# A change to a kernel

A Trainium2 kernel in Tile. Each change is traced through the code before it is run; then its result is given, and at the end why.

## The inputs

From the reference program:

~~~python
kernel_name = 'mk_adj_ffn_d2_adj_256_067d38'
~~~

The reference program's inputs, by name, type and shape:

~~~text
x: float32 [64, 256, 256]
adj: int32 [256, 256]
L0_gnn_W: float32 [256, 256]
L0_gnn_a: float32 [128]
L0_ffn_weight: float32 [256, 256]
L0_ffn_bias: float32 [256]
L1_gnn_W: float32 [256, 256]
L1_gnn_a: float32 [512, 1]
L1_ffn_router_w: float32 [8, 256]
L1_ffn_w1: float32 [8, 256, 256]
L1_ffn_b1: float32 [8, 256]
L1_ffn_w2: float32 [8, 256, 256]
L1_ffn_b2: float32 [8, 256]
~~~

## The kernel

This version passes the check below.

~~~python
import heapq
from contextlib import ExitStack
import concourse.bass as bass
import concourse.tile as tile
from concourse import mybir
from concourse._compat import with_exitstack
from concourse.masks import make_identity
F32 = mybir.dt.float32
I32 = mybir.dt.int32
AF = mybir.ActivationFunctionType
ALU = mybir.AluOpType
AX = mybir.AxisListType
P = 128
SLOT_ENGINES = [mybir.EngineType.SP, mybir.EngineType.PE, mybir.EngineType.DVE]
SYNC = mybir.DependencyQuery.ANY_SYNC
AFTER = mybir.DependencyInfo(mybir.DependencyClass.Sync, mybir.DependencyReason.DATA)
def rows_to_all(ap: bass.AP, n: int) -> bass.AP:
    return bass.AP(tensor=ap.tensor, offset=ap.offset, ap=[[0, P], [1, n]])
@with_exitstack
def kernel_body(
    ctx: ExitStack,
    tc: tile.TileContext,
    x: bass.AP,
    adj: bass.AP,
    w0: bass.AP,
    a0: bass.AP,
    wf: bass.AP,
    bf: bass.AP,
    w1g: bass.AP,
    a1g: bass.AP,
    router: bass.AP,
    w1: bass.AP,
    b1: bass.AP,
    w2: bass.AP,
    b2: bass.AP,
    out: bass.AP,
):
    nc = tc.nc
    B, N, D = x.shape
    E = router.shape[0]
    H = 4
    HD = D // H
    KT = D // P
    NT = N // P
    EPS = 1e-5
    SLOPE0, SLOPE1 = 0.2, 0.01
    CHUNKS = (4,) * 12 + (2,) * 6 + (1, 1)
    ROUTED = sum(CHUNKS)
    DENSE = B - ROUTED
    assert DENSE > 0
    NTC = max(CHUNKS) * NT
    PAIR = 2 * P
    CAP = ROUTED * NT * P // PAIR + 1
    ROW = D + 4
    TICKS = 3
    const = ctx.enter_context(tc.tile_pool(name="const", bufs=1))
    io = ctx.enter_context(tc.tile_pool(name="io", bufs=2))
    work = ctx.enter_context(tc.tile_pool(name="work", bufs=2))
    small = ctx.enter_context(tc.tile_pool(name="small", bufs=4))
    keep = ctx.enter_context(tc.tile_pool(name="keep", bufs=1))
    psum = ctx.enter_context(tc.tile_pool(name="psum", bufs=2, space=bass.MemoryType.PSUM))
    def bank(name, shape):
        t = psum.tile([P, 2 * D], F32, tag="bank", name=name, bufs=8)
        n = 1
        for s in shape:
            n *= s
        t = t[:, :n]
        if len(shape) == 2:
            t = t.rearrange("p (a b) -> p a b", a=shape[0])
        elif len(shape) == 3:
            t = t.rearrange("p (a b c) -> p a b c", a=shape[0], b=shape[1])
        return t
    x_rows = x.rearrange("b n d -> (b n) d")
    out_rows = out.rearrange("b n d -> (b n) d")
    def load_batch(b):
        t = io.tile([P, NT, D], F32, tag="xin", name=f"xin_{b}", bufs=6)
        nc.sync.dma_start(
            out=t, in_=x_rows[b * N : (b + 1) * N, :].rearrange("(t p) d -> p t d", p=P)
        )
        return t
    def load_blocks(b):
        t = io.tile([P, N // S, KT * S], F32, tag="xblk", name=f"xblk_{b}", bufs=3)
        for g in range(P // S):
            nc.sync.dma_start(
                out=t[g * S : (g + 1) * S],
                in_=x[b].rearrange("(c q) (g f) -> g q c f", q=S, g=P // S)[g],
            )
        return t
    S = 32
    def turned(dst, blocks):
        nc.vector.transpose(
            dst.rearrange("p k (c q) -> p k c q", q=S),
            blocks.rearrange("p c (a k) -> p k c a", k=KT),
        )
        return dst
    def by_block(ap):
        return ap.rearrange("p (a k) -> p k a", k=KT)
    AHEAD, BLOCKS_AHEAD = 3, 2
    ident = const.tile([P, P], F32, tag="ident", name="ident")
    make_identity(nc, ident)
    ones = const.tile([P, P], F32, tag="ones", name="ones")
    nc.vector.memset(ones, 1.0)
    mean_w = const.tile([P, P], F32, tag="mean_w", name="mean_w")
    nc.vector.memset(mean_w, 1.0 / D)
    mhalf = const.tile([P, 2 * NT], F32, tag="mhalf", name="mhalf")
    nc.vector.memset(mhalf, -0.5)
    masks = [
        const.tile([P, NT, N], F32, tag=f"mask{layer}", name=f"mask{layer}") for layer in range(2)
    ]
    def fill_mask(layer, op):
        mf = work.tile([P, NT, N], F32, tag="xT", name=f"maskf{layer}", bufs=4)
        nc.vector.tensor_scalar(mf, adj_i, 0.0, None, op0=op)
        yield 90
        pm = bank("pm", [NT, N])
        for t in range(NT):
            for j in range(NT):
                nc.tensor.transpose(
                    pm[:, j, t * P : (t + 1) * P], mf[:, t, j * P : (j + 1) * P], ident
                )
        nc.scalar.copy(masks[layer], pm)
    def center(w, cols):
        pc = bank("pc", [cols])
        for k in range(KT):
            nc.tensor.matmul(pc, mean_w, w[:, k, :], start=(k == 0), stop=(k == KT - 1))
        yield 90
        for k in range(KT):
            nc.vector.tensor_sub(w[:, k, :], w[:, k, :], pc)
    def gnn_weights(w, a, heads, slope, name):
        rows = lambda w, k: (
            w.rearrange("(p k) o -> k p o", k=KT) if heads > 1
            else w.rearrange("(k p) o -> k p o", k=KT)
        )[k]
        d = D // heads
        wx = const.tile([P, KT, heads, d + 3], F32, tag=name, name=name)
        for k in range(KT):
            nc.sync.dma_start(
                out=wx[:, k, :, :d],
                in_=rows(w, k).rearrange("p (h d) -> p h d", h=heads),
            )
        av = work.tile([P, 2, d], F32, tag="e" if heads > 1 else "x2", name=name + "_a",
            bufs=1 if heads > 1 else 4)
        nc.scalar.dma_start(out=av.rearrange("p s d -> p (s d)"), in_=rows_to_all(a, 2 * d))
        flat = wx.rearrange("p k h c -> p k (h c)")
        return flat, lambda: score_columns(wx, av, heads, slope, name)
    def score_columns(wx, av, heads, slope, name):
        d = D // heads
        flat = wx.rearrange("p k h c -> p k (h c)")
        nc.vector.tensor_scalar(av[:, 0, :], av[:, 0, :], 1.0 - slope, None, op0=ALU.mult)
        prods = []
        for k in range(KT):
            eng = nc.vector if heads > 1 and k == 0 else nc.gpsimd
            prod = work.tile(
                [P, 2, heads, d], F32, tag=("hp", "x1", "rel", "base")[k + (0 if heads > 1 else KT)],
                name=f"{name}_p{k}", bufs=2 if heads == 1 and k else 1,
            )
            for i, part in enumerate((1, 0)):
                eng.tensor_tensor(
                    prod[:, i], wx[:, k, :, :d],
                    av[:, part : part + 1, :].to_broadcast([P, heads, d]), ALU.mult,
                )
            prods.append(prod)
        yield 90
        for k, prod in enumerate(prods):
            nc.vector.tensor_reduce(
                wx[:, k, :, d : d + 2].rearrange("p h c -> p c h"), prod, AX.X, ALU.add
            )
        for k in range(KT):
            nc.vector.tensor_scalar(
                wx[:, k, :, d + 2 : d + 3], wx[:, k, :, d : d + 1], slope - 1.0, None,
                op0=ALU.mult,
            )
        yield 90
        yield from center(flat, heads * (d + 3))
    wx0, prepare0 = gnn_weights(w0, a0, H, SLOPE0, "wx0")
    adj_i = io.tile([P, NT, N], adj.dtype, tag="xr", name="adj_i", bufs=5)
    nc.scalar.dma_start(out=adj_i, in_=adj.rearrange("(t p) j -> p t j", p=P))
    xblk = {0: load_blocks(0)}
    xin = {0: load_batch(0)}
    for _ in prepare0():
        pass
    warm = small.tile([P, 1], F32, tag="warm", name="warm", bufs=1)
    nc.scalar.activation(warm, ones[:, :1], AF.Exp)
    for _ in fill_mask(0, ALU.is_gt):
        pass
    wx1, prepare1 = gnn_weights(w1g, a1g, 1, SLOPE1, "wx1")
    wf_in = work.tile([P, KT, D], F32, tag="xT", name="wf_in", bufs=4)
    xblk.update({b: load_blocks(b) for b in range(1, BLOCKS_AHEAD)})
    xin.update({b: load_batch(b) for b in range(1, AHEAD)})
    nc.scalar.dma_start(out=wf_in, in_=wf.rearrange("(t p) i -> p t i", p=P))
    wfT = const.tile([P, KT, D], F32, tag="wfT", name="wfT")
    bias_f = const.tile([P, D], F32, tag="bias_f", name="bias_f")
    nc.scalar.dma_start(out=bias_f, in_=rows_to_all(bf, D))
    def prepare_f():
        pw = bank("pw", [KT, D])
        for t in range(KT):
            for k in range(KT):
                nc.tensor.transpose(
                    pw[:, k, t * P : (t + 1) * P], wf_in[:, t, k * P : (k + 1) * P], ident
                )
        yield 5
        nc.scalar.copy(wfT, pw)
        yield 90
        yield from center(wfT, D)
        nc.vector.tensor_scalar(bias_f, bias_f, -1.0, None, op0=ALU.add)
    r_in = work.tile([E, D], F32, tag="base", name="r_in")
    nc.scalar.dma_start(out=r_in, in_=router)
    rT = const.tile([P, KT, E], F32, tag="rT", name="rT")
    def prepare_r():
        pr = bank("pr", [KT, E])
        for k in range(KT):
            nc.tensor.transpose(pr[:, k, :], by_block(r_in)[:, k], ident[:E, :E])
        nc.vector.tensor_copy(rT, pr)
    C_B1, WROW = KT * D, KT * D + 64
    WBUFS, XBUFS, YBUFS = 7, 5, 9
    wpack = tc.dram_tile([E, P, WROW], F32, name="wpack")
    w2s = const.tile([P, E, KT * D], F32, tag="w2s", name="w2s")
    b2s = const.tile([P, E, D], F32, tag="b2s", name="b2s")
    def pack_expert(e):
        wt = io.tile([P, WROW], F32, tag="we", name=f"wt_{e}", bufs=WBUFS)
        nc.vector.memset(wt[:, C_B1:], 0.0)
        nc.sync.dma_start(
            out=wt[:, :C_B1].rearrange("p (k f) -> p k f", k=KT),
            in_=w1[e].rearrange("(p k) f -> p k f", p=P),
        )
        nc.sync.dma_start(
            out=wt[:, C_B1 : C_B1 + KT], in_=b1[e].rearrange("(t p) -> p t", p=P)
        )
        nc.sync.dma_start(
            out=w2s[:, e, :].rearrange("p (k f) -> p k f", k=KT),
            in_=w2[e].rearrange("(k p) f -> p k f", p=P),
        )
        nc.sync.dma_start(out=b2s[:, e, :], in_=rows_to_all(b2[e], D))
        yield 90
        nc.sync.dma_start(out=wpack[e], in_=wt)
    xs_d = tc.dram_tile([(E * CAP + 1) * PAIR, ROW], F32, name="xs")
    fill = const.tile([P, 2, ROW], F32, tag="fill", name="fill")
    nc.gpsimd.memset(fill, 0.0)
    nc.gpsimd.iota(
        fill[:, :, D : D + 1].bitcast(I32), pattern=[[1, 2], [1, 1]], base=(B - 1) * N,
        channel_multiplier=2,
    )
    nc.vector.memset(fill[:, :, D + 1 : D + 2], -1.0)
    based = []
    def fill_spare():
        nc.sync.dma_start(
            out=xs_d[E * CAP * PAIR :, :].rearrange("(p t) c -> p t c", t=2), in_=fill
        )
        d = nc.sync.dma_start(
            out=out_rows[(B - 1) * N :, :].rearrange("(p t) c -> p t c", t=2), in_=fill[:, :, :D]
        )
        tc.add_to_no_dep_group("out", d.ins)
        based.append(d.ins)
        yield 90
    def once(work):
        work()
        return
        yield
    setup = [
        prepare_f, prepare1, lambda: fill_mask(1, ALU.not_equal), lambda: once(prepare_r)
    ]
    setup += [lambda e=e: pack_expert(e) for e in range(E)] + [fill_spare]
    tri = const.tile([P, P], F32, tag="tri", name="tri")
    nc.gpsimd.memset(tri, 0.0)
    nc.gpsimd.affine_select(
        out=tri, in_=tri, pattern=[[1, P]], base=0, channel_multiplier=-1,
        compare_op=ALU.is_gt, fill=-1.0,
    )
    def iota(shape, pattern, base, by_partition, name):
        t = const.tile([P] + shape, F32, tag=name, name=name)
        nc.gpsimd.iota(
            t, pattern=pattern, base=base, channel_multiplier=by_partition,
            allow_small_or_imprecise_dtypes=True,
        )
        return t
    JOBS = 2 * E
    em8 = iota([E], [[1, E]], -E, 0, "em8")
    jrow = iota([JOBS], [[1, JOBS]], 0, 0, "jrow")
    region = iota([E], [[CAP, E]], 0, 0, "region")
    scan_mask = const.tile([P, E, NTC], F32, tag="scan_mask", name="scan_mask")
    nc.vector.memset(scan_mask, 1.0)
    nc.vector.memset(scan_mask[:, :, 0:1], 0.0)
    half_done = []
    def norm_stats(src):
        stats = small.tile([P, NT, 6], F32, tag="stats", name="stats")
        if half_done:
            mv, rstd = half_done[0]
            at = NT
        else:
            mv = small.tile([P, 2 * NT, 2], F32, tag="mv", name="mv", bufs=4)
            rstd = small.tile([P, 2 * NT], F32, tag="rstd", name="rstd", bufs=5)
            half_done.append((mv, rstd))
            at = 0
        for t in range(NT):
            nc.vector.bn_stats(stats[:, t, :], src[:, t, :])
            nc.vector.bn_aggr(mv[:, at + t, :], stats[:, t, :])
        if at:
            finish_norms(2 * NT)
        return mv[:, at : at + NT, :], rstd[:, at : at + NT]
    def finish_norms(n):
        mv, rstd = half_done.pop()
        nc.gpsimd.tensor_scalar_add(rstd[:, :n], mv[:, :n, 1], EPS)
        nc.gpsimd.tensor_tensor(rstd[:, :n], rstd[:, :n], mhalf[:, :n], ALU.pow)
    def transposed(src, tag="xT", bufs=4, blocks=False):
        pt = bank("pt", [KT, N])
        for t in range(NT):
            for k in range(KT):
                nc.tensor.transpose(
                    pt[:, k, t * P : (t + 1) * P],
                    by_block(src[:, t, :])[:, k] if blocks else src[:, t, k * P : (k + 1) * P],
                    ident,
                )
        dst = work.tile([P, KT, N], F32, tag=tag, name="xT", bufs=bufs)
        nc.scalar.copy(dst, pt)
        return dst
    def projected(xT, wx, heads, rstd):
        d = D // heads
        pqs = []
        for t in range(NT):
            pq = bank("pq", [heads, d + 3])
            for k in range(KT):
                nc.tensor.matmul(
                    pq.rearrange("p h c -> p (h c)"), xT[:, k, t * P : (t + 1) * P], wx[:, k, :],
                    start=(k == 0), stop=(k == KT - 1),
                )
            pqs.append(pq)
        q = work.tile([P, NT, heads, d + 3], F32, tag=f"q{heads}", name="q",
                       bufs=3 if heads > 1 else 2)
        for t, pq in enumerate(pqs):
            nc.scalar.activation(
                q[:, t, :, d:], pq[:, :, d:], AF.Exp, scale=rstd[:, t : t + 1]
            )
        return q, pqs
    def scaled(q, pqs, heads, rstd):
        d = D // heads
        for t, pq in enumerate(pqs):
            nc.vector.scalar_tensor_tensor(
                q[:, t, :, :d], pq[:, :, :d], rstd[:, t : t + 1],
                q[:, t, :, d : d + 1].to_broadcast([P, heads, d]), op0=ALU.mult, op1=ALU.mult,
            )
    q1s = []
    for i in range(2):
        t = keep.tile([P, NT, D + 1], F32, tag=f"q1_{i}", name=f"q1_{i}")
        nc.gpsimd.memset(t[:, :, D:], 1.0)
        q1s.append(t)
    def projected1(xT, rstd, b):
        q = q1s[b % 2]
        pqs = []
        for t in range(NT):
            pq = bank("pq", [D + 3])
            for k in range(KT):
                nc.tensor.matmul(
                    pq, xT[:, k, t * P : (t + 1) * P], wx1[:, k, :],
                    start=(k == 0), stop=(k == KT - 1),
                )
            pqs.append(pq)
        ex = small.tile([P, NT, 3], F32, tag="ex1", name="ex1")
        for t, pq in enumerate(pqs):
            nc.scalar.activation(ex[:, t, :], pq[:, D:], AF.Exp, scale=rstd[:, t : t + 1])
            nc.scalar.activation(
                q[:, t, :D], pq[:, :D], AF.Copy, scale=rstd[:, t : t + 1]
            )
        me = work.tile([P, NT, N], F32, tag="me", name="me", bufs=1)
        for j in range(NT):
            nc.scalar.activation(me[:, j, :], masks[1][:, j, :], AF.Copy, scale=ex[:, j, 0:1])
        return q, ex, me
    def scores1(ex, me):
        pd = bank("pd", [N])
        for t in range(NT):
            nc.tensor.transpose(
                pd[:, t * P : (t + 1) * P], ex[:, t, 1:2].to_broadcast([P, P]), ident
            )
        z = work.tile([P, NT, N], F32, tag="z", name="z", bufs=6)
        for j in range(NT):
            nc.vector.scalar_tensor_tensor(
                z[:, j, :], pd, ex[:, j, 2:3], me[:, j, :], op0=ALU.max, op1=ALU.mult
            )
        return z
    def scores(q, heads, hs, mask, probs):
        d = D // heads
        pd = bank("pd", [len(hs), N])
        for i, h in enumerate(hs):
            for t in range(NT):
                nc.tensor.transpose(
                    pd[:, i, t * P : (t + 1) * P],
                    q[:, t, h, d + 1 : d + 2].to_broadcast([P, P]), ident,
                )
        for i, h in enumerate(hs):
            z = work.tile([P, NT, N], F32, tag="z", name="z", bufs=6)
            for j in range(NT):
                nc.vector.scalar_tensor_tensor(
                    z[:, j, :], pd[:, i, :], q[:, j, h, d + 2 : d + 3], mask[:, j, :],
                    op0=ALU.max, op1=ALU.mult,
                )
            probs.append(z)
    def attended(q, heads, probs):
        d = D // heads
        pvs = []
        for t in range(NT):
            pv = bank("pv", [heads, d + 1])
            for h, z in enumerate(probs):
                for j in range(NT):
                    nc.tensor.matmul(
                        pv[:, h, :], z[:, j, t * P : (t + 1) * P], q[:, j, h, : d + 1],
                        start=(j == 0), stop=(j == NT - 1),
                    )
            pvs.append(pv)
        rinv = small.tile([P, NT, heads], F32, tag=f"rinv{heads}", name="rinv")
        for t, pv in enumerate(pvs):
            nc.vector.reciprocal(rinv[:, t, :, None], pv[:, :, d : d + 1])
        return pvs, rinv
    def batch_layers(b, c0, xng, lg):
        xb = xblk.pop(b)
        if b + BLOCKS_AHEAD < B:
            xblk[b + BLOCKS_AHEAD] = load_blocks(b + BLOCKS_AHEAD)
        xT = turned(work.tile([P, KT, N], F32, tag="xT", name="xT", bufs=4), xb)
        yield 40
        x0 = xin.pop(b)
        if b + AHEAD < B:
            xin[b + AHEAD] = load_batch(b + AHEAD)
        _, rstd = norm_stats(x0)
        yield 20
        q, pqs = projected(xT, wx0, H, rstd)
        yield -28
        scaled(q, pqs, H, rstd)
        yield 10
        probs = []
        scores(q, H, range(0, 2), masks[0], probs)
        yield 10
        scores(q, H, range(2, 4), masks[0], probs)
        yield 50
        pvs, rinv = attended(q, H, probs)
        hp = work.tile([P, NT, D], F32, tag="hp", name="hp", bufs=1)
        early = b < EARLY
        for t, pv in enumerate(pvs):
            if early:
                for h in range(H):
                    nc.scalar.activation(
                        hp[:, t, h * HD : (h + 1) * HD], pv[:, h, :HD], AF.Copy,
                        scale=rinv[:, t, h : h + 1],
                    )
                continue
            nc.vector.tensor_tensor(
                hp[:, t, :].rearrange("p (h d) -> p h d", h=H), pv[:, :, :HD],
                rinv[:, t, :, None].to_broadcast([P, H, HD]), ALU.mult,
            )
        yield 5
        ex = work.tile([P, NT, D], F32, tag="e", name="e", bufs=1)
        nc.scalar.activation(ex, hp, AF.Exp)
        x1 = work.tile([P, NT, D], F32, tag="x1", name="x1", bufs=1)
        nc.vector.scalar_tensor_tensor(x1, hp, 0.0, x0, op0=ALU.max, op1=ALU.add)
        nc.vector.scalar_tensor_tensor(x1, ex, 1.0, x1, op0=ALU.min, op1=ALU.add)
        x1b = work.tile([P, NT, D], F32, tag="x1b", name="x1b", bufs=1)
        eng = nc.gpsimd if early else nc.vector
        eng.tensor_add(x1b, x1, bias_f[:, None, :].to_broadcast([P, NT, D]))
        yield 30
        _, rstd = norm_stats(x1)
        xT = transposed(x1)
        yield 70
        pf = bank("pf", [NT, D])
        for t in range(NT):
            for k in range(KT):
                nc.tensor.matmul(
                    pf[:, t, :], xT[:, k, t * P : (t + 1) * P], wfT[:, k, :],
                    start=(k == 0), stop=(k == KT - 1),
                )
        x2 = work.tile([P, NT, D], F32, tag="x2", name="x2", bufs=4)
        for t in range(NT):
            nc.vector.scalar_tensor_tensor(
                x2[:, t, :], pf[:, t, :], rstd[:, t : t + 1], x1b[:, t, :],
                op0=ALU.mult, op1=ALU.add,
            )
        _, rstd = norm_stats(x2)
        yield 60
        xT = transposed(x2)
        yield 20
        q, ex, me = projected1(xT, rstd, b)
        yield 25
        z = scores1(ex, me)
        yield 40
        pvs, rinv = attended(q[:, :, None, :], 1, [z])
        yield 5
        rel = work.tile([P, NT, D], F32, tag="rel", name="rel", bufs=1)
        for t, pv in enumerate(pvs):
            nc.scalar.activation(
                rel[:, t, :], pv[:, 0, :D], AF.Relu, scale=rinv[:, t, :]
            )
        yield 60
        nc.vector.tensor_add(x2, x2, rel)
        mv, rstd = norm_stats(x2)
        yield 15
        by = small.tile([P, 2, NT], F32, tag="by", name="by")
        nc.vector.scalar_tensor_tensor(
            by[:, 0], mv[:, :, 0], -1.0, rstd, op0=ALU.mult, op1=ALU.mult
        )
        nc.vector.tensor_scalar(by[:, 1], rstd, 1.0, None, op0=ALU.add)
        yield 50
        xe = keep.tile([P, NT, ROW], F32, tag="xng", name="xng", bufs=XNG)
        dense = b >= ROUTED
        base = work.tile([P, NT, D], F32, tag="dbase" if dense else "base", name="base")
        for t in range(NT):
            nc.scalar.activation(
                xe[:, t, :D], x2[:, t, :], AF.Identity, bias=by[:, 0, t : t + 1],
                scale=rstd[:, t : t + 1],
            )
        for t in range(NT):
            nc.scalar.activation(
                base[:, t, :], x2[:, t, :], AF.Identity, bias=by[:, 0, t : t + 1],
                scale=by[:, 1, t : t + 1],
            )
        nc.gpsimd.iota(
            xe[:, :, D : D + 1].bitcast(I32), pattern=[[P, NT], [1, 1]], base=b * N,
            channel_multiplier=1,
        )
        xng.append(xe)
        yield 55
        if not dense:
            d = nc.sync.dma_start(
                out=out_rows[b * N : (b + 1) * N, :].rearrange("(t p) d -> p t d", p=P), in_=base
            )
            tc.declare_no_dep(
                d.ins, query=SYNC, group="out", reason="no row is added to before its chunk has been sent"
            )
            tc.add_to_no_dep_group("out", d.ins)
            based.append(d.ins)
            nc.sync.nop()
        xT = transposed(xe[:, :, :D], *(("xTd", DENSE) if dense else ()), blocks=True)
        yield 45 if early else 35
        pl = bank("pl", [NT, E])
        for t in range(NT):
            for k in range(KT):
                nc.tensor.matmul(
                    pl[:, t, :], xT[:, k, t * P : (t + 1) * P], rT[:, k, :],
                    start=(k == 0), stop=(k == KT - 1),
                )
        nc.vector.tensor_copy(lg[:, c0 : c0 + NT, :], pl)
        if dense:
            dense_batch[b] = dict(base=base, xT=xT)
    XNG = 8
    EARLY = 16
    dense_batch = {}
    def whole(out, in_):
        big = 1.5 * 2.0**23
        nc.vector.tensor_scalar(out, in_, big, None, op0=ALU.add)
        nc.vector.tensor_scalar(out, out, -big, None, op0=ALU.add)
    def chunk_tile(shape, name, c, bufs=2, dt=F32):
        return keep.tile([P] + shape, dt, tag=name, name=f"{name}_{c}", bufs=bufs)
    def top_two(c, nt, lg, first):
        rt = lambda shape, name: chunk_tile(shape, name, c)
        vec, tt = nc.vector, nc.vector.tensor_tensor
        emb = em8[:, None, :].to_broadcast([P, nt, E])
        ohs, tops, lcur = rt([2, nt, E], "ohs"), [], lg
        for k in range(2):
            top = rt([nt], f"top{k}")
            vec.tensor_reduce(top, lcur, AX.X, ALU.max)
            eq = rt([nt, E], "eq")
            tt(eq, lcur, top[:, :, None].to_broadcast([P, nt, E]), ALU.is_equal)
            tt(eq, eq, emb, ALU.mult)
            least = rt([nt], "least") if k else first
            vec.tensor_reduce(least, eq, AX.X, ALU.min)
            oh = ohs[:, k]
            tt(oh, emb, least[:, :, None].to_broadcast([P, nt, E]), ALU.is_equal)
            if k == 0:
                lcur = rt([nt, E], "l2")
                vec.scalar_tensor_tensor(lcur, oh, -3.0e38, lg, op0=ALU.mult, op1=ALU.add)
            tops.append(top)
        ed = rt([nt], "ed")
        tt(ed, tops[1], tops[0], ALU.subtract)
        return ohs, ed
    def two_weights(less, second, ed):
        nc.vector.tensor_scalar(less, ed, 1.0, None, op0=ALU.add)
        nc.vector.reciprocal(less, less)
        nc.vector.tensor_tensor(second, ed, less, ALU.mult)
        nc.vector.tensor_tensor(less, less, second, ALU.subtract)
    rows = [keep.tile([P, E], F32, tag="rows", name="rows")]
    nc.vector.tensor_scalar(rows[0], region, float(PAIR), None, op0=ALU.mult)
    used = keep.tile([P, E], F32, tag="used", name="used")
    nc.vector.tensor_copy(used, region)
    shift = keep.tile([P, E + 1], F32, tag="shift", name="shift")
    nc.vector.memset(shift, float(E * CAP))
    def allot(c, n, last):
        rt = lambda shape, name, bufs=2, dt=F32: chunk_tile(shape, name, c, bufs, dt)
        vec, tt = nc.vector, nc.vector.tensor_tensor
        full = rt([E], "full")
        vec.tensor_scalar(
            full, rows[0], 1.0 / PAIR, ((PAIR - 1.0 if last else 0.0) - (PAIR - 1.0) / 2) / PAIR,
            op0=ALU.mult, op1=ALU.add,
        )
        whole(full, full)
        wait = rt([E], "wait")
        tt(wait, full, used, ALU.subtract)
        ends = rt([E], "ends")
        vec.tensor_tensor_scan(ends, ones[:, :E], wait, 0.0, ALU.mult, ALU.add)
        start = rt([E], "start")
        tt(start, ends, wait, ALU.subtract)
        tt(shift[:, :E], used, start, ALU.subtract)
        took = rt([E], "took")
        vec.tensor_scalar(took, start, -1.0, float(n), op0=ALU.mult, op1=ALU.add)
        vec.scalar_tensor_tensor(took, took, 0.0, wait, op0=ALU.max, op1=ALU.min)
        tt(used, used, took, ALU.add)
        step = rt([E], "step")
        tt(step, shift[:, 1:], shift[:, :E], ALU.subtract)
        yield
        past = rt([n, E], "past")
        tt(
            past, ends[:, None, :].to_broadcast([P, n, E]),
            jrow[:, :n, None].to_broadcast([P, n, E]), ALU.is_le,
        )
        ef = rt([n], "ef", 8)
        vec.tensor_reduce(ef, past, AX.X, ALU.add)
        ids = rt([2, n], "ids", 8, I32)
        vec.tensor_scalar(ids[:, 0], ef, float(E - 1), None, op0=ALU.min)
        vec.tensor_scalar(ef, ef, float(E - 1), float(-E), op0=ALU.min, op1=ALU.add)
        tt(past, past, step[:, None, :].to_broadcast([P, n, E]), ALU.mult)
        pair_of = rt([n], "pair_of")
        vec.tensor_reduce(pair_of, past, AX.X, ALU.add)
        vec.scalar_tensor_tensor(
            pair_of, pair_of, shift[:, 0:1], jrow[:, :n], op0=ALU.add, op1=ALU.add
        )
        vec.tensor_scalar(ids[:, 1], pair_of, float(E * CAP), None, op0=ALU.min)
        yield ids, ef
    WHY = "counts of at most E (E - 1 at most), and a pair of the regions or the spare one"
    GROUP = 8
    def expert_pair(j, n, ids, ef, regs, needs):
        i = j % GROUP
        upto = min(j + GROUP, n)
        if i == 0:
            _, regs["e"] = nc.values_load_multi_w_load_instructions(
                ids[0:1, 0, j:upto], engines=[mybir.EngineType.SP], min_val=0, max_val=E - 1,
                skip_runtime_bounds_check_because=WHY,
            )
            _, regs["t"] = nc.values_load_multi_w_load_instructions(
                ids[0:1, 1, j:upto], engines=[mybir.EngineType.SP], min_val=0, max_val=E * CAP,
                skip_runtime_bounds_check_because=WHY,
            )
        e_sp, t_sp = regs["e"][i], regs["t"][i]
        xr = io.tile([P, PAIR // S, KT * S], F32, tag="xr", name="xr", bufs=XBUFS)
        loads = [
            nc.sync.dma_start(
                out=xr[g * S : (g + 1) * S],
                in_=xs_d.rearrange("(t c q) f -> t q c f", c=PAIR // S, q=S)[
                    bass.ds(t_sp, 1), :, :, g * KT * S : (g + 1) * KT * S
                ].rearrange("t q c f -> (t q) c f"),
            )
            for g in range(P // S)
        ]
        xt = small.tile([P, 2, ROW - D], F32, tag="xt", name="xt", bufs=14)
        loads.append(
            nc.sync.dma_start(
                out=xt,
                in_=xs_d.rearrange("(t k p) c -> t p k c", p=P, k=2)[
                    bass.ds(t_sp, 1), :, :, D:
                ].rearrange("t p k c -> (t p) k c"),
            )
        )
        for load in loads:
            tc.add_to_no_dep_group("rows", load.ins)
            for name in needs:
                tc.add_manual_dep(
                    load.ins, name, AFTER, reason="any sent row may lie in the pair"
                )
        yield 90
        we = io.tile([P, WROW], F32, tag="we", name="we", bufs=WBUFS)
        nc.sync.dma_start(
            out=we, in_=wpack[bass.ds(e_sp, 1), :, :].rearrange("e p c -> (e p) c")
        )
        yield 95 if more else 75
        xT = turned(work.tile([P, KT, PAIR], F32, tag="sT", name="sT", bufs=3), xr)
        w = small.tile([P, 2], F32, tag="w", name="w", bufs=12)
        yield 30
        yield 30
        hT = hidden(xT, we)
        yield -65
        nc.vector.scalar_tensor_tensor(
            w[:, :, None], xt[:, :, 1:2], ef[:, j : j + 1], xt[:, :, 2:3],
            op0=ALU.is_equal, op1=ALU.mult,
        )
        nc.vector.tensor_tensor(w[:, :, None], w[:, :, None], xt[:, :, 3:4], ALU.add)
        yield 80
        if i == 0:
            _, regs["x"] = nc.values_load_multi_w_load_instructions(
                ids[0:1, 0, j:upto], engines=[mybir.EngineType.PE, mybir.EngineType.DVE],
                min_val=0, max_val=E - 1, skip_runtime_bounds_check_because=WHY,
            )
        y = result(hT, bass.ds(regs["x"][i], 1))
        yield 2
        for t in range(2):
            nc.scalar.activation(y[:, t, :], y[:, t, :], AF.Copy, scale=w[:, t : t + 1])
        scatters.append((y, xt))
    def hidden(xT, we):
        ph = bank("ph", [KT, PAIR])
        for f in range(KT):
            for k in range(KT):
                nc.tensor.matmul(
                    ph[:, f, :], we[:, k * D + f * P : k * D + (f + 1) * P], xT[:, k, :],
                    start=(k == 0), stop=(k == KT - 1),
                )
        hT = work.tile([P, KT, PAIR], F32, tag="hT", name="hT", bufs=5)
        for f in range(KT):
            nc.scalar.activation(
                hT[:, f, :], ph[:, f, :], AF.Gelu, bias=we[:, C_B1 + f : C_B1 + f + 1]
            )
        return hT
    def product(hT, e):
        py = bank("py", [2, D])
        for t in range(2):
            for f in range(KT):
                nc.tensor.matmul(
                    py[:, t, :], hT[:, f, t * P : (t + 1) * P],
                    w2s[:, e, f * D : (f + 1) * D].rearrange("p e c -> p (e c)"),
                    start=(f == 0), stop=(f == KT - 1),
                )
        return py
    def result(hT, e):
        py = product(hT, e)
        y = io.tile([P, 2, D], F32, tag="y", name="y", bufs=YBUFS)
        nc.vector.tensor_add(y, py, b2s[:, e, :].to_broadcast([P, 2, D]))
        return y
    scatters, added = [], []
    def scatter():
        y, xt = scatters.pop(0)
        before = added[-2:] + based
        based.clear()
        for t in range(2):
            d = nc.gpsimd.indirect_dma_start(
                out=out_rows, out_offset=bass.IndirectOffsetOnAxis(
                    ap=xt[:, t, 0:1].bitcast(I32), axis=0
                ),
                in_=y[:, t, :], in_offset=None, compute_op=ALU.add,
            )
            nc.gpsimd.nop()
            tc.declare_no_dep(
                d.ins, query=SYNC, group="out", keep=before,
                reason="the rows of a pair are all different",
            )
            for ins in before:
                tc.add_manual_dep(d.ins, ins.name, AFTER, reason="added to before")
            tc.add_to_no_dep_group("out", d.ins)
            added.append(d.ins)
    def dense_expert(e):
        yield 90
        we = io.tile([P, WROW], F32, tag="we", name="we", bufs=WBUFS)
        nc.sync.dma_start(out=we, in_=wpack[e])
        yield 40
        for b in range(ROUTED, B):
            own = dense_batch[b]
            yield 35
            hT = hidden(own["xT"], we)
            yield -85
            py = product(hT, slice(e, e + 1))
            for t in range(NT):
                for add in (py[:, t, :], b2s[:, e, :]):
                    nc.vector.scalar_tensor_tensor(
                        own["base"][:, t, :], add, own["w"][:, t, e : e + 1],
                        own["base"][:, t, :], op0=ALU.mult, op1=ALU.add,
                    )
            if e == E - 1:
                begin(store_dense(b), 99)
    def store_dense(b):
        own = dense_batch[b]
        yield 99
        while b == B - 1 and (scatters or len(added) < 2 * PAIRS):
            yield 99
        d = nc.sync.dma_start(
            out=out_rows[b * N : (b + 1) * N, :].rearrange("(t p) d -> p t d", p=P),
            in_=own["base"],
        )
        before = added[-2:] + based if b == B - 1 else []
        tc.declare_no_dep(
            d.ins, query=SYNC, group="out", keep=before,
            reason="no row is added to here, or every add is in their chain",
        )
        for ins in before:
            tc.add_manual_dep(d.ins, ins.name, AFTER, reason="filling rows were added here")
        tc.add_to_no_dep_group("out", d.ins)
        nc.sync.nop()
    active = []
    waiting, dense_jobs = [], []
    sent = []
    def begin(job, rank):
        active.append([rank, len(order), job])
        order.append(job)
    order, order_steps = [], []
    def send(xe, at):
        d = nc.gpsimd.indirect_dma_start(
            out=xs_d[: E * CAP * PAIR, :],
            out_offset=bass.IndirectOffsetOnAxis(ap=at, axis=0), in_=xe, in_offset=None,
        )
        tc.declare_no_dep(
            d.ins, query=SYNC, group="rows", reason="sent rows are all different, and none is in a full pair"
        )
        tc.add_to_no_dep_group("rows", d.ins)
        sent.append(d.ins.name)
        nc.gpsimd.nop()
    def later(rank, *phases):
        yield rank
        while more and order_steps[-1] % TICKS not in phases:
            yield rank
    def route(c, row0, nt, n, last, xng, lg):
        rt = lambda shape, name, bufs=2, dt=F32: chunk_tile(shape, name, c, bufs, dt)
        vec, tt = nc.vector, nc.vector.tensor_tensor
        yield -90
        tail = rt([nt, 3], "tail")
        ohs, ed = top_two(c, nt, lg, tail[:, :, 0])
        m = rt([E, nt], "m")
        tt(m.rearrange("p e t -> p t e"), ohs[:, 0], ohs[:, 1], ALU.add)
        spread = nt == NTC
        yield from later(90, *((0,) if spread else (1, 2)))
        mf = m.rearrange("p e t -> p (e t)")
        pp = bank("pp", [2, E, nt])
        nc.tensor.matmul(pp[:, 0].rearrange("p e t -> p (e t)"), tri, mf, start=True, stop=True)
        nc.tensor.matmul(pp[:, 1].rearrange("p e t -> p (e t)"), ones, mf, start=True, stop=True)
        both = rt([2, E, nt], "both")
        vec.tensor_copy(both, pp)
        pre, tot = both[:, 0], both[:, 1]
        nc.scalar.activation(ed, ed, AF.Exp)
        tt(tot[:, :, 0], tot[:, :, 0], rows[0], ALU.add)
        run = rt([E, nt], "run")
        if nt == NTC:
            vec.tensor_tensor_scan(
                run.rearrange("p e t -> p (e t)"), scan_mask.rearrange("p e t -> p (e t)"),
                tot.rearrange("p e t -> p (e t)"), 0.0, ALU.mult, ALU.add,
            )
        else:
            for e in range(E):
                vec.tensor_tensor_scan(
                    run[:, e, :], ones[:, :nt], tot[:, e, :], 0.0, ALU.mult, ALU.add
                )
        rows[0] = run[:, :, nt - 1]
        tt(pre, pre, run, ALU.add)
        if spread:
            yield from later(90, 2)
        tt(
            ohs, ohs, pre.rearrange("p e t -> p t e")[:, None].to_broadcast([P, 2, nt, E]),
            ALU.mult,
        )
        posf = rt([2, nt], "posf")
        vec.tensor_reduce(posf, ohs, AX.X, ALU.add)
        pos = rt([2, nt], "pos", 4, I32)
        vec.tensor_copy(pos, posf)
        yield from later(90, *((0,) if spread else (1, 2)))
        two_weights(tail[:, :, 1], tail[:, :, 2], ed)
        for i, xe in enumerate(xng):
            vec.tensor_copy(xe[:, :, D + 1 :], tail[:, i * NT : (i + 1) * NT, :])
        parts = allot(c, n, False)
        if n and not spread:
            next(parts)
            ids, ef = next(parts)
        if last:
            ends_at = rt([E], "ends_at", 2, I32)
            vec.tensor_copy(ends_at, rows[0])
        yield 95
        mark = len(sent)
        for t in range(nt):
            for k in range(2):
                send(xng[t // NT][:, t % NT, :], pos[:, k, t : t + 1])
            if n and spread and t in (1, 4):
                ids, ef = next(parts) or (None, None)
            if not last:
                yield 95
            elif t % 2:
                yield 95
        needs = sent[mark:]
        if n:
            regs = {}
            waiting.extend(
                lambda j=j: expert_pair(j, n, ids, ef, regs, needs) for j in range(n)
            )
        if last:
            parts = allot(c + 1, FLUSH, True)
            next(parts)
            ids2, ef2 = next(parts)
            _, ends_sp = nc.values_load_multi_w_load_instructions(
                ends_at[0:1, :], engines=[mybir.EngineType.SP], min_val=0,
                max_val=(E * CAP - 1) * PAIR, skip_runtime_bounds_check_because="rows of a region",
            )
            filled = []
            for e in range(E):
                d = nc.sync.dma_start(
                    out=xs_d[bass.ds(ends_sp[e], PAIR), :].rearrange("(p t) c -> p t c", t=2),
                    in_=fill,
                )
                tc.declare_no_dep(
                    d.ins, query=SYNC, group="rows", reason="filling rows lie behind an expert's last row"
                )
                tc.add_to_no_dep_group("rows", d.ins)
                filled.append(d.ins.name)
                nc.sync.nop()
            yield 95
            regs2 = {}
            waiting.extend(
                lambda j=j: expert_pair(j, FLUSH, ids2, ef2, regs2, filled)
                for j in range(FLUSH)
            )
    def route_dense(b, lg):
        c = len(CHUNKS) + 1 + b - ROUTED
        ohs, ed = top_two(c, NT, lg, chunk_tile([NT], "first", c))
        yield 75
        nc.scalar.activation(ed, ed, AF.Exp)
        two = chunk_tile([2, NT], "two", c)
        two_weights(two[:, 0], two[:, 1], ed)
        nc.vector.tensor_tensor(two[:, 0], two[:, 0], two[:, 1], ALU.add)
        w = chunk_tile([NT, E], "wd", c, DENSE)
        nc.vector.tensor_tensor(
            ohs, ohs, two[:, :, :, None].to_broadcast([P, 2, NT, E]), ALU.mult
        )
        nc.vector.tensor_tensor(w, ohs[:, 0], ohs[:, 1], ALU.add)
        dense_batch[b]["w"] = w
        if b == B - 1:
            dense_jobs.extend(lambda e=e: dense_expert(e) for e in range(E))
    FLUSH = 2 * (E - 1)
    PAIRS = ROUTED * NT + E - 1
    def jobs():
        b = done = taken = 0
        for c, nb in enumerate(CHUNKS + (1,) * DENSE):
            nt = nb * NT
            lg = keep.tile([P, nt, E], F32, tag="lg", name=f"lg_{c}", bufs=7)
            xng = []
            row0 = b * N
            done += nt
            n = max(done - (E - 1) - taken, 0) if b < ROUTED else 0
            taken += n
            for i in range(nb):
                def job(b=b, c=c, i=i, nb=nb, nt=nt, n=n, lg=lg, xng=xng, row0=row0):
                    yield from batch_layers(b, i * NT, xng, lg)
                    if i == nb - 1:
                        if b >= ROUTED:
                            yield 65
                            yield from route_dense(b, lg)
                        else:
                            yield from route(c, row0, nt, n, b == ROUTED - 1, xng, lg)
                yield job()
                b += 1
    batches = jobs()
    step, more, credit = 2, True, 0.0
    DRAIN_AT, QUIET = TICKS * (B - 4), TICKS * B + 17
    SETUP_AT = 4
    with tc.manual_schedule():
        while more or active or waiting or dense_jobs or scatters:
            phase = step % TICKS
            if phase == 2 and more:
                nxt = next(batches, None)
                more = nxt is not None
                if more:
                    begin(nxt, 25)
            if step >= SETUP_AT and setup:
                begin(setup.pop(0)(), 90)
            if step >= QUIET:
                if waiting and len(scatters) < 3:
                    begin(waiting.pop(0)(), 90)
            elif phase == 1:
                credit = min(credit + 3.0, 2.0 if step < DRAIN_AT else 3.0)
                while waiting and credit >= 1.0:
                    credit -= 1.0
                    begin(waiting.pop(0)(), 90)
            if dense_jobs and step % DENSE == 0:
                begin(dense_jobs.pop(0)(), 90)
            if scatters:
                def one():
                    scatter()
                    return
                    yield
                begin(one(), 97)
            order_steps.append(step)
            queue = [(a[0], a[1], a) for a in active]
            heapq.heapify(queue)
            while queue:
                *_, entry = heapq.heappop(queue)
                if half_done and entry[0] > 75:
                    finish_norms(NT)
                entry[0] = next(entry[2], None)
                if entry[0] is not None and entry[0] < 0:
                    entry[0] = -entry[0]
                    heapq.heappush(queue, (entry[0], entry[1], entry))
            if half_done:
                finish_norms(NT)
            active[:] = [a for a in active if a[0] is not None]
            step += 1
_INS = [
    "x", "adj", "L0_gnn_W", "L0_gnn_a", "L0_ffn_weight", "L0_ffn_bias", "L1_gnn_W", "L1_gnn_a",
    "L1_ffn_router_w", "L1_ffn_w1", "L1_ffn_b1", "L1_ffn_w2", "L1_ffn_b2",
]
_OUTS = [((64, 256, 256), "float32")]
def kernel(**inputs):
    import numpy as _np
    import concourse.bacc as _bacc
    import concourse.tile as _tile
    from concourse import mybir as _mybir
    from concourse.bass_utils import run_bass_kernel_spmd as _run
    nc = _bacc.Bacc("TRN2", target_bir_lowering=False, num_devices=1)
    arrays, args = {}, []
    for name in _INS:
        a = _np.ascontiguousarray(inputs[name])
        arrays[f"in_{name}_dram"] = a
        args.append(
            nc.dram_tensor(
                f"in_{name}_dram", a.shape, _mybir.dt.from_np(a.dtype), kind="ExternalInput"
            ).ap()
        )
    for i, (shape, dtype) in enumerate(_OUTS):
        dt = _mybir.dt.from_np(_np.dtype(dtype))
        args.append(nc.dram_tensor(f"out_{i}_dram", shape, dt, kind="ExternalOutput").ap())
    with _tile.TileContext(nc) as tc:
        kernel_body(tc, *args)
    r = _run(nc, [arrays], core_ids=[0])
    got = tuple(r.results[0][f"out_{i}_dram"] for i in range(len(_OUTS)))
    return got[0]
~~~

## The check

Each version is built for the chip and then run in the instruction-level simulator with its race detector on. The run must end, and the outputs must be finite and agree with the reference within bounds. A version can fail by a data race, a semaphore race, a deadlock, NaN or inf, wrong values, a read of memory that it has not written, or a refusal by the build. The simulator fills memory that was never written with NaN and refuses most reads of bytes that still belong to an earlier tile. Tile gives a tile its slot at its first write; tiles of one tag take their slots in the order in which the code first writes them, while other ready work may be reordered; a deadlock over slots is found when the kernel is built.

## Change 1, to the kernel above

~~~diff
--- before.py
+++ after.py
@@ -44,7 +44,7 @@
     NT = N // P
     EPS = 1e-5
     SLOPE0, SLOPE1 = 0.2, 0.01
-    CHUNKS = (4,) * 12 + (2,) * 6 + (1, 1)
+    CHUNKS = (4,) * 12 + (2,) * 5 + (1, 1, 1)
     ROUTED = sum(CHUNKS)
     DENSE = B - ROUTED
     assert DENSE > 0
@@ -211,7 +211,7 @@
             nc.tensor.transpose(pr[:, k, :], by_block(r_in)[:, k], ident[:E, :E])
         nc.vector.tensor_copy(rT, pr)
     C_B1, WROW = KT * D, KT * D + 64
-    WBUFS, XBUFS, YBUFS = 7, 5, 9
+    WBUFS, XBUFS, YBUFS = 7, 5, 7
     wpack = tc.dram_tile([E, P, WROW], F32, name="wpack")
     w2s = const.tile([P, E, KT * D], F32, tag="w2s", name="w2s")
     b2s = const.tile([P, E, D], F32, tag="b2s", name="b2s")
@@ -496,7 +496,8 @@
         yield 50
         xe = keep.tile([P, NT, ROW], F32, tag="xng", name="xng", bufs=XNG)
         dense = b >= ROUTED
-        base = work.tile([P, NT, D], F32, tag="dbase" if dense else "base", name="base")
+        base = work.tile([P, NT, D], F32, tag="dbase" if dense else "base", name="base",
+                         bufs=DENSE if dense else 2)
         for t in range(NT):
             nc.scalar.activation(
                 xe[:, t, :D], x2[:, t, :], AF.Identity, bias=by[:, 0, t : t + 1],
@@ -804,15 +805,20 @@
         m = rt([E, nt], "m")
         tt(m.rearrange("p e t -> p t e"), ohs[:, 0], ohs[:, 1], ALU.add)
         spread = nt == NTC
-        yield from later(90, *((0,) if spread else (1, 2)))
+        if spread:
+            yield from later(45, 1)
+        else:
+            yield from later(90, 1, 2)
         mf = m.rearrange("p e t -> p (e t)")
         pp = bank("pp", [2, E, nt])
         nc.tensor.matmul(pp[:, 0].rearrange("p e t -> p (e t)"), tri, mf, start=True, stop=True)
         nc.tensor.matmul(pp[:, 1].rearrange("p e t -> p (e t)"), ones, mf, start=True, stop=True)
+        nc.scalar.activation(ed, ed, AF.Exp)
+        if spread:
+            yield 90
         both = rt([2, E, nt], "both")
         vec.tensor_copy(both, pp)
         pre, tot = both[:, 0], both[:, 1]
-        nc.scalar.activation(ed, ed, AF.Exp)
         tt(tot[:, :, 0], tot[:, :, 0], rows[0], ALU.add)
         run = rt([E, nt], "run")
         if nt == NTC:
@@ -827,8 +833,9 @@
                 )
         rows[0] = run[:, :, nt - 1]
         tt(pre, pre, run, ALU.add)
+        two_weights(tail[:, :, 1], tail[:, :, 2], ed)
         if spread:
-            yield from later(90, 2)
+            yield 90
         tt(
             ohs, ohs, pre.rearrange("p e t -> p t e")[:, None].to_broadcast([P, 2, nt, E]),
             ALU.mult,
@@ -837,8 +844,8 @@
         vec.tensor_reduce(posf, ohs, AX.X, ALU.add)
         pos = rt([2, nt], "pos", 4, I32)
         vec.tensor_copy(pos, posf)
-        yield from later(90, *((0,) if spread else (1, 2)))
-        two_weights(tail[:, :, 1], tail[:, :, 2], ed)
+        if not spread:
+            yield from later(90, 1, 2)
         for i, xe in enumerate(xng):
             vec.tensor_copy(xe[:, :, D + 1 :], tail[:, i * NT : (i + 1) * NT, :])
         parts = allot(c, n, False)
~~~

### Trace

1. The diff, in order.
 - `CHUNKS`: 12 fours, 5 twos and 3 ones. It drives `ROUTED`, `DENSE`, `CAP`, `PAIRS`, the row count of `xs_d`, and the bufs of `xTd` and `wd`.
 - `YBUFS` 9 to 7: tag `y`.
 - `base`: `bufs=DENSE` for `dbase`, 2 for `base`.
 - `route`: spread chunks wait with `later(45, 1)`; `Exp` on `ed` moves ahead of the copy of `pp`; a `yield 90` now lies between the `pp` matmuls and `tensor_copy(both, pp)`. This touches one PSUM bank.
 - `route`: `two_weights` moves ahead of `pos`, and a plain `yield 90` replaces `later(90, 2)`.
 - `route`: the last `later` remains only for non-spread chunks.

2. Counts. ROUTED = 48+10+3 = 61 and DENSE = 3. `len(CHUNKS)` is 20 before and after, so the `route_dense` names run 21 to 23 and the flush uses 20. CAP = 61·2·128/256+1 = 62. An expert receives at most 61·256 rows, because a token's two experts differ. The last filler therefore ends at 62·256 = CAP·PAIR, within its region. The pairs taken sum to 122−7 = 115, and FLUSH adds 14, giving 129. PAIRS = 61·2+7 = 129, so `len(added) < 2 * PAIRS` ends at 258 and `store_dense(63)` is released. Closed.

3. SBUF bytes per partition. `y` loses 2·2048; `dbase` and `xTd` each gain 2048; `wd` gains 64. The net is +64. The total must be formed, since the pools are large.
 - const: 16384 (`w2s`) + 8192 (`b2s`) + 4096 (masks) + 2144 + 2072 + 2048 + 2080 + 1024 and the small ones = 40552.
 - io: 12288 + 6144 + 10240 + 16128 + 14336 = 59136.
 - work: 80160 (`z` 12288, `hT` 10240, `xT` and `x2` 8192 each, `q4` 6432, `xTd`, `dbase`, `sT` 6144 each, `base` 4096, and `e`, `hp`, `x1`, `rel`, `x1b`, `me` 2048 each).
 - keep: 16640 + 4112 + 1792 + about 8068 = 30612. small: about 1268.
 - Sum 211728; rounding each tile up to 32 bytes adds about 1040, giving 212768. The Trainium skill's SBUF page leaves about 208 KiB, which is 212992. It fits, with little to spare. Cutting `y` by exactly two pays for the third dense batch.

4. `dbase` must hold batches 61, 62 and 63 at once, since `own["base"]` is read until the stores. Its default would have been 2; `bufs=DENSE` gives 3. `xTd` and `wd` get 3 through DENSE. `r_in` and the `score_columns` product under tag `base` still use 2 slots. Closed by `bufs=DENSE if dense else 2`.

5. Step times. Batch b begins at 2+3b, and 18 positive yields put `top_two` at T = 2+3b+18, phase 2. Old spread path: `pp` and `both` at T+1, `pos` at T+3, tail copies at T+4, sends from T+5. New: T+1 is phase 0 and waits; T+2 is phase 1 and issues `pp` at rank 45; T+3 does `both`, `run` and `two_weights`; T+4 does `pos` and the tail copies; sends start at T+5. The first send stays at the same step, so the `allot` calls at t = 1 and 4 keep their places.

6. Does a late send strand an `xng` slot? Batch 4c+8+i writes its `xe` at T+13+3i, where T is chunk c's. The sends of batch i in the chunk are at T+5+2i and T+6+2i, earlier for i = 0 to 3. The singles send sooner. Eight slots suffice.

7. Who writes the moved operands? `two_weights` reads `ed` after `Exp`, which is now before the yield, and writes columns 1 and 2 of `tail`; column 0 came from `top_two`. The tail copies come later in both branches. For non-spread chunks the order is Exp, `both`, `run`, `two_weights`, `pos`, copies. `rows[0]` at `both` is the preceding chunk's `run`: spread chunks are 12 steps apart, and `run` has 2 bufs with one predecessor live. Closed.

8. The held bank. `pp` is written at T+2 rank 45 and read at T+3 rank 90. Between them the layer code first writes: at phase 1, `pv` twice, `pf` and `pt`; at phase 2, `pd`, `pv` twice, `pt` and `pl`; any expert work adds more. That is nine or more out of 8 slots. Is that a cycle? With a free pool, slots are given out as they are released, so `pp` pins one bank and seven rotate. The other tiles are read in the segment that writes them, or soon after: `pv` at rank 5 of the next step, `pq` at rank 28 of its own step. At most two or three are open at once. A strictly rotating allocator would instead make the ninth wait on a DVE copy behind later work, which would be a cycle; Tile's described allocator draws from a free pool. For the data it reads, the copy waits only on the two matmuls, whose inputs `tri`, `ones` and `m` are ready. It closes, with this as the residual risk.

9. PSUM collision and accumulation: `pp[:, 0]` and `pp[:, 1]` share a bank, each a single start/stop matmul on disjoint columns. The second start clears bits only, as the Trainium skill's PSUM page says, and nothing accumulates afterwards. The copy comes after both by Tile's tracking. The size is 2·8·8 = 128 fp32, under one bank.

10. The end of the run. `more` turns false at step 194. Chunk 16 extends `waiting` at 199, 17 at 199 after it, 18 at 202, 19 at 204, flush at 205. `allot` runs at 194, 196, 199, 202, 204, in chunk order. Singles come 3 steps apart: `tail`, `ohs` and `run`, with two slots each, free in time. `ids` for the flush (204) needs chunk 12's slot; its last pair begins at 187 and loads its last registers at 192. Eight bufs suffice.

11. `y` with 7 slots. A pair begun at u writes `y` at u+5 and is queued at u+6; one scatter leaves per step. With three pairs per three steps: at u+8, two old ones plus three new make 5. Around QUIET = 209, pairs of 208 (three) and at most one each step after: at 215 there are at most 4 queued and 1 new, 5 in all. `len(scatters) < 3` holds back more. Seven is enough.

12. Dense work: experts begin at steps divisible by 3 from 213, read `we` until v+5, and process 61, 62, 63 one per step, so no two experts meet on one `base`. `we`: three pairs plus two dense live, 5 of 7. `own["w"]` for 63 is written before `dense_jobs` is extended. Rows of batch 61 now have no routed base store and no adds; `store_dense(61)` alone writes them.

13. Weighing: no certain fault was found. The riskiest access is `tensor_copy(both, pp)` a step after the matmuls; it closes by the free pool and by inputs already available. Next is the SBUF total, balanced by `YBUFS` = 7. The forecast is a pass, with a slot deadlock as the main alternative.

Verdict before the run: it passes the check (chance of passing: 82 in 100).

### Result

The version passed the check.

## Why change 1 passed

A near version deadlocked:

~~~text
DeadlockException: Deadlock detected!
Tile base_19470 (needed by I-19473, InstActivation from kernel.py::506) is waiting for a slot of tag 'dbase' of pool 'work' (bufs=2); all of that tag's slots are held by base_18961, base_19226.
Tile we_19831 (needed by I-19832, InstDMACopy from kernel.py::663) is waiting for a slot of tag 'we' (without tag= or offset=, a tile's tag is its name) of pool 'io' (bufs=7); all of that tag's slots are held by we_19455, we_19457, we_19459, we_19645, we_19647, we_19649, we_19747.
If the tiles on a line above must be live at the same time, raise bufs= for their tag or give some of them another tag.
  line 1008, in kernel: with _tile.TileContext(nc) as tc:
~~~

From that version to this one:

~~~diff
--- before.py
+++ after.py
@@ -497,5 +497,6 @@
         xe = keep.tile([P, NT, ROW], F32, tag="xng", name="xng", bufs=XNG)
         dense = b >= ROUTED
-        base = work.tile([P, NT, D], F32, tag="dbase" if dense else "base", name="base")
+        base = work.tile([P, NT, D], F32, tag="dbase" if dense else "base", name="base",
+                         bufs=DENSE if dense else 2)
         for t in range(NT):
             nc.scalar.activation(
~~~

The place most easily broken is the residual tile of the dense batches. With `CHUNKS` ending in three ones, `ROUTED` is 61 and `DENSE` is 3. Each dense batch keeps `base` in `dense_batch[b]`, and `dense_expert` adds to all of them for every expert; `store_dense` begins only at `e == E - 1`. The dense jobs themselves are queued only after the last batch is routed. So three `dbase` tiles are live together, while pool `work` defaults to `bufs=2`.

The near version lacks `bufs=DENSE if dense else 2`. Its message says a `base` tile, needed by an `InstActivation`, waits for tag `dbase` with `bufs=2`, both slots held by two earlier `base` tiles. Those are likely batches 61 and 62, with 63 waiting: 63 must be written before the dense experts can finish, and only they lead to the stores that release 61 and 62. The `we` line is likely a consequence, as weight loads pile up behind it. The changed line gives three slots and breaks the cycle. `YBUFS` 9 to 7 frees 4096 bytes, against 2048 each for the extra `dbase` and `xTd`. The rule comes from the code and the message.

On a chip. No chip run of this version is shown, and a pass in the simulator leaves that open.

The trace in hindsight. The forecast was right. Step 4 decided it: three dense tiles held until the stores, and a default of two. Step 8 rests partly on a reading of the builder's slot allocator, and step 3 on rounding and tile sums close to the limit; the pass settles that this build found neither a bank cycle nor a lack of space. Step 12's "two dense live, 5 of 7" is an estimate of schedule, not proved, and the pass leaves only its outcome settled. Step 10 is false in one detail, "loads its last registers at 192": chunk 12 has `n` = 4, so only its pair `j` = 0 passes `if i == 0` and loads registers. That pair begins at 184 and makes its last load at 189; the pair begun at 187 loads none. The `ids` slot is free even sooner, so the conclusion stands.

To carry over. When a constant raises how many batches stay live until a common final loop, check that every tag those batches hold, including ones on a pool's default `bufs`, has as many slots as live tiles.
